# A change to a kernel

A Trainium2 kernel in Tile. Each change is traced through the code before it is run; then its result is given, and at the end why.

## The inputs

The reference program's inputs, by name, type and shape:

~~~text
x: float32 [2, 512, 1024]
ctx_4096: float32 [2, 1024, 1024]
L0_attn_Wq: float32 [1024, 1024]
L0_attn_Wk: float32 [1024, 256]
L0_attn_Wv: float32 [1024, 256]
L0_attn_Wo: float32 [1024, 1024]
L0_xattn_x1_scale: float32 [1]
L0_xattn_x1_zp: float32 [1]
L0_xattn_x2_scale: float32 [1]
L0_xattn_x2_zp: float32 [1]
L0_ffn_weight: float32 [1024, 1024]
L0_ffn_bias: float32 [1024]
~~~

## The kernel

This version passes the check below.

~~~python
from contextlib import ExitStack
import math
import concourse.bass as bass
import concourse.tile as tile
from concourse import mybir
from concourse.masks import make_identity
from concourse._compat import with_exitstack
F32 = mybir.dt.float32
F16 = mybir.dt.float16
BF16 = mybir.dt.bfloat16
I32 = mybir.dt.int32
I16 = mybir.dt.int16
U8 = mybir.dt.uint8
AF = mybir.ActivationFunctionType
ALU = mybir.AluOpType
AX = mybir.AxisListType
PSUM = bass.MemoryType.PSUM
ET = mybir.EngineType
ORDERED = {ET.PE, ET.Activation, ET.DVE, ET.Pool}
B, T, D = 2, 512, 1024
T_ = T
LEAD = 5
ZERO, LN0, LN1, LNP, LNQ = 51.0, 2.5, 18.0, 3.3, 3.4
V0T = (22, 24, 26, 28)
XT = (-9, -8, -7, -6)
V1T = (39, 43, 47, 50)
WD = 1.05
ZB = 36
MB = -12
LNH = (1, 0)
NS = 12
AW, R0, RA, RH, RL = 8.0, 8.9, 11.6, 12.8, 13.9
TB, TC = 19.0, 35.0
SPL, TRN, ROW = 11.3, 12.2, 12.5
PVT = (9.6, 10.8, 12.2, 13.0)
ADD = ((1, 13.0), (2, 15.9), (3, 18.0))
SUM = 21.3
FIN = (22.0, 22.7, 25.0, 26.0, 28.0, 28.9, 30.0)
NT = T // 128
KT = D // 128
NH, NKV, HD = 32, 8, 32
GS = NH // NKV
EPS = 1e-5
NEG = -3.0e38
@with_exitstack
def layer_kernel(
    ctx: ExitStack,
    tc: tile.TileContext,
    x: bass.AP,
    cx: bass.AP,
    wq: bass.AP,
    wk: bass.AP,
    wv: bass.AP,
    wo: bass.AP,
    s1: bass.AP,
    z1: bass.AP,
    s2: bass.AP,
    z2: bass.AP,
    fwt: bass.AP,
    fb: bass.AP,
    cosd: bass.AP,
    sind: bass.AP,
    out: bass.AP,
):
    nc = tc.nc
    V, A, G, PE = nc.vector, nc.scalar, nc.gpsimd, nc.tensor
    A.preload_act_table_set("natural_log_exp_and_others")
    cnt = [0]
    def mk(pool, shape, dt, tag, **k):
        cnt[0] += 1
        return pool.tile(list(shape), dt, tag=tag, name=f"{tag}_{cnt[0]}", **k)
    const = ctx.enter_context(tc.tile_pool(name="const", bufs=1))
    small = ctx.enter_context(tc.tile_pool(name="small", bufs=4))
    big = ctx.enter_context(tc.tile_pool(name="big", bufs=1))
    ps_s = ctx.enter_context(tc.tile_pool(name="ps_s", bufs=2, space=PSUM))
    ps_t = ctx.enter_context(tc.tile_pool(name="ps_t", bufs=2, space=PSUM))
    ps_v = ctx.enter_context(tc.tile_pool(name="ps_v", bufs=3, space=PSUM))
    ps_a = ctx.enter_context(tc.tile_pool(name="ps_a", bufs=1, space=PSUM))
    rawp = ctx.enter_context(tc.tile_pool(name="rawp", bufs=4))
    wp = ctx.enter_context(tc.tile_pool(name="wp", bufs=6))
    identf = mk(const, [128, 128], F32, "identf")
    make_identity(nc, identf)
    ident16 = mk(const, [128, 128], F16, "ident16")
    V.tensor_copy(ident16, identf)
    identb = mk(const, [128, 128], BF16, "identb")
    V.tensor_copy(identb, identf)
    ones = mk(const, [128, 128], F32, "ones")
    V.memset(ones, 1.0)
    onesb = mk(const, [128, 128], BF16, "onesb")
    V.memset(onesb, 1.0)
    nmask = mk(const, [128, 128], BF16, "nmask")
    V.memset(nmask, 0.0)
    G.affine_select(nmask, nmask, pattern=[[-1, 128]], compare_op=ALU.is_ge, fill=NEG, base=0, channel_multiplier=1)
    cosb = mk(const, [128, T], F32, "cosb")
    sinb = mk(const, [128, T], F32, "sinb")
    ctxT = [mk(big, [128, 2, KT, T], F16, f"ctx{b}") for b in range(B)]
    def rstd_of(mv, n=128):
        v = mk(small, [128, 1], F32, "rs_v")
        V.tensor_scalar(v, mv[:, 1:2], EPS, None, ALU.add)
        ln = mk(small, [128, 1], F32, "rs_ln")
        A.activation(ln, v, AF.Ln)
        y = mk(small, [128, 1], F32, "rs_y")
        A.activation(y, ln, AF.Exp, scale=-0.5)
        t = mk(small, [128, 1], F32, "rs_t")
        V.tensor_tensor(t, y, y, ALU.mult)
        V.scalar_tensor_tensor(t, t, -0.5, v, ALU.mult, ALU.mult)
        r = mk(small, [128, 1], F32, "rs_r")
        V.scalar_tensor_tensor(r, t, 1.5, y, ALU.add, ALU.mult)
        return r
    def stats(xt):
        st = mk(small, [128, 2, 6], F32, "bnst")
        for i in range(2):
            V.bn_stats(st[:, i, :], xt[:, i * 512:(i + 1) * 512])
        mv = mk(small, [128, 2], F32, "bnmv")
        V.bn_aggr(mv, st)
        return mv, rstd_of(mv)
    def wload(src):
        sv = src.rearrange("(k p) n -> p k n", p=128)
        raws = []
        for h in range(2):
            raw = mk(rawp, [128, 4, 256], F32, "raw")
            nc.sync.dma_start(out=raw, in_=sv[:, 4 * h:4 * h + 4, :])
            raws.append(raw)
        return raws
    def wsplit_at(T, src, wf, done, n=128, dt=1.0, eng=None, lo_t=None, lead=5.0):
        st = {}
        kk = 512 // n
        np_ = KT // kk
        def load():
            if n == 256:
                st["raws"] = wload(src())
            else:
                raw = mk(rawp, [128, KT, n], F32, "raw")
                nc.sync.dma_start(out=raw, in_=src().rearrange("(k p) n -> p k n", p=128))
                st["raws"] = [raw]
        def raw_(i):
            m = np_ // len(st["raws"])
            return st["raws"][i // m][:, (i % m) * kk:(i % m + 1) * kk, :]
        def out_(j, i):
            return st["w"][j][:, i * kk:(i + 1) * kk, :]
        def square(i):
            if i == 0:
                st["w"] = wf()
                st["ss"] = mk(small, [128, np_], F32, f"w_ss{np_}", bufs=2)
            A.activation(out_(0, i), raw_(i), AF.Square, accum_out=st["ss"][:, i:i + 1])
        def total():
            st["tot"] = mk(ps_s, [128, 512], F32, "s")
            PE.matmul(st["tot"][:, 0:np_], lhsT=ones, rhs=st["ss"], start=True, stop=True)
        def clamp():
            n2 = st["n2"] = mk(small, [128, 1], F32, "w_n2", bufs=2)
            V.tensor_reduce(n2, st["tot"][:, 0:np_], AX.X, ALU.add)
            V.tensor_scalar(n2, n2, 1e-36, 1e38, ALU.max, ALU.min)
        def root():
            ln = mk(small, [128, 1], F32, "w_ln", bufs=2)
            A.activation(ln, st["n2"], AF.Ln)
            st["p"] = mk(small, [128, 1], F32, "w_p", bufs=2)
            A.activation(st["p"], ln, AF.Exp, scale=-0.5)
        def power():
            cnt[0] += 1
            p2 = st["p2"] = const.tile([128, 1], F32, tag=f"w_p2_{cnt[0]}", name=f"w_p2_{cnt[0]}")
            V.tensor_scalar(p2.bitcast(I32), st["p"].bitcast(I32), 0x7F800000, None, ALU.bitwise_and)
            st["sg"] = mk(small, [128, 1], F32, "w_sg", bufs=2)
            V.tensor_scalar(st["sg"], p2, 16384.0, None, ALU.mult)
            done(p2)
        def high(i):
            if eng is None:
                A.activation(out_(0, i), raw_(i), AF.Copy, scale=st["sg"])
            elif eng is V:
                V.tensor_scalar(out_(0, i), raw_(i), st["sg"], None, ALU.mult)
            else:
                G.tensor_scalar(raw_(i), raw_(i), st["sg"], 1.0, ALU.mult, ALU.mult)
                V.tensor_copy(out_(0, i), raw_(i))
        def low(i):
            if eng is G:
                G.tensor_tensor(out_(1, i), raw_(i), out_(0, i), ALU.subtract)
            else:
                V.scalar_tensor_tensor(out_(1, i), raw_(i), st["sg"], out_(0, i), ALU.mult, ALU.subtract)
        at_(T - lead, load)
        for i in range(np_):
            at_(T + dt * i, lambda i=i: square(i))
        e = T + dt * (np_ - 1)
        at_(e + dt + 0.4, total)
        at_(e + dt + 0.6, clamp)
        at_(e + dt + 0.9, root)
        at_(e + dt + 1.2, power)
        for i in range(np_):
            at_(e + dt + 1.5 + dt * i, lambda i=i: high(i))
            at_(e + dt + 2.1 + dt * i if lo_t is None else lo_t[i], lambda i=i: low(i))
    def mm3(ps, wh, wl, ah, al, kt, nk, wside):
        pairs = ((wh, ah), (wl, ah), (wh, al)) if wside else ((ah, wh), (al, wh), (ah, wl))
        for i, (l, r) in enumerate(pairs):
            PE.matmul(ps, lhsT=l, rhs=r, start=(kt == 0 and i == 0), stop=(kt == nk - 1 and i == 2))
    ev = []
    def at_(t, fn):
        ev.append((t, len(ev), fn))
    def flush(end=None):
        todo = sorted((e for e in ev if end is None or e[0] < end), key=lambda v: v[:2])
        ev[:] = [e for e in ev if end is not None and e[0] >= end]
        for _, _, fn in todo:
            fn()
    woT = []
    so = [None] * 4
    def wo_prep(T, h, c, lo_t=None):
        n = 2 * h + c
        cs = slice(c * 256, (c + 1) * 256)
        def half():
            if len(woT) == h:
                woT.append(mk(xnp, [128, 2, KT, 512], F16, "big16"))
            return woT[h][:, 0, :, cs], woT[h][:, 1, :, cs]
        def done(p):
            s = so[n] = const.tile([128, 1], F32, tag=f"so{n}", name=f"so{n}")
            V.tensor_tensor(s, p, wsc["v"], ALU.mult)
            V.reciprocal(s, s)
            V.tensor_scalar(s, s, 2.0 ** -24, None, ALU.mult)
        wsplit_at(T, lambda: wo[:, n * 256:(n + 1) * 256], half, done, n=256, lo_t=lo_t)
    wsc = {}
    sc = mk(const, [128, 4], F32, "sc")
    inv = mk(const, [128, 2], F32, "inv")
    cc = mk(const, [128, 2], F32, "cc")
    cu = mk(const, [128, 2], U8, "cu")
    rr = mk(const, [128, 2], F32, "rr")
    ncc = mk(const, [128, 2], F32, "ncc")
    s12 = mk(const, [128, 4], F32, "s12")
    def scalars():
        for i, a in enumerate((s1, z1, s2, z2)):
            nc.sync.dma_start(out=sc[:, i:i + 1], in_=a.partition_broadcast(128))
        for i in range(2):
            V.reciprocal(inv[:, i:i + 1], sc[:, 2 * i:2 * i + 1])
            V.tensor_copy(cu[:, i:i + 1], sc[:, 2 * i + 1:2 * i + 2])
            V.tensor_copy(cc[:, i:i + 1], cu[:, i:i + 1])
            V.tensor_tensor(rr[:, i:i + 1], sc[:, 2 * i + 1:2 * i + 2], cc[:, i:i + 1], ALU.subtract)
        V.tensor_scalar(ncc, cc, -1.0, None, ALU.mult)
        V.tensor_tensor(s12[:, 0:1], sc[:, 0:1], sc[:, 2:3], ALU.mult)
        V.scalar_tensor_tensor(s12[:, 1:2], rr[:, 0:1], -1.0, s12[:, 0:1], ALU.mult, ALU.mult)
        V.scalar_tensor_tensor(s12[:, 2:3], rr[:, 1:2], -1.0, s12[:, 0:1], ALU.mult, ALU.mult)
        V.tensor_tensor(s12[:, 3:4], rr[:, 0:1], rr[:, 1:2], ALU.mult)
        V.scalar_tensor_tensor(s12[:, 3:4], s12[:, 3:4], float(D), s12[:, 0:1], ALU.mult, ALU.mult)
    NTI = B * NT
    x2s = {}
    tl_st = [{} for _ in range(NTI)]
    def wo_half(i, h, T=None, pool=None, tag="v", wd=WD):
        b, tt = divmod(i, NT)
        st = tl_st[i]
        cols = slice(tt * 128, (tt + 1) * 128)
        pool = ps_v if pool is None else pool
        def begin():
            if h == 0:
                if b == 0:
                    st["x1"] = mk(wp, [128, D], F32, "w_hl")
                else:
                    if tt == 0:
                        x2s[b] = mk(big, [128, NT, D], F32, "ctx0")
                    st["x1"] = x2s[b][:, tt, :]
                nc.sync.dma_start(out=st["x1"], in_=x[b, cols, :])
        def mm(k):
            if k == 0:
                st["ps", h] = mk(pool, [128, 512], F32, tag)
            mm3(st["ps", h], woT[h][:, 0, k, :], woT[h][:, 1, k, :], ctxT[b][:, 0, k, cols], ctxT[b][:, 1, k, cols], k, KT, False)
        def evac():
            for j in range(2):
                js = slice(h * 512 + j * 256, h * 512 + (j + 1) * 256)
                V.scalar_tensor_tensor(st["x1"][:, js], st["ps", h][:, j * 256:(j + 1) * 256], so[2 * h + j], st["x1"][:, js], ALU.mult, ALU.add)
        if T is None:
            begin()
            for k in range(KT):
                mm(k)
            evac()
            return
        at_(T - 4, begin)
        for k in range(KT):
            at_(T + wd * k, lambda k=k: mm(k))
        at_(T + wd * KT, evac)
    def t_wo(i):
        b, tt = divmod(i, NT)
        st = tl_st[i]
        if "x1" not in st:
            for h in range(2):
                wo_half(i, h)
        st["rt"] = mk(const, [128, 1], F32, f"rt{i}")
        mv, r = stats(st["x1"])
        a1 = mk(small, [128, 2], F32, "a1")
        V.tensor_tensor(a1[:, 0:1], r, inv[:, 0:1], ALU.mult)
        V.tensor_tensor(a1[:, 1:2], mv[:, 0:1], a1[:, 0:1], ALU.mult)
        V.tensor_tensor(a1[:, 1:2], sc[:, 1:2], a1[:, 1:2], ALU.subtract)
        q1u = mk(t1, [128, D], U8, "q8", bufs=2)
        V.tensor_scalar(q1u, st["x1"], a1[:, 0:1], a1[:, 1:2], ALU.mult, ALU.add)
        q1 = mk(t1, [128, D], BF16, "q16", bufs=2)
        rs = mk(small, [128, 1], F32, "rsum")
        A.activation(q1, q1u, AF.Identity, bias=ncc[:, 0:1], accum_out=rs)
        V.tensor_scalar(st["rt"], rs, s12[:, 2:3], s12[:, 3:4], ALU.mult, ALU.add)
        tp = mk(ps_s, [128, KT, 128], BF16, "s")
        for k in range(KT):
            PE.transpose(tp[:, k, :], q1[:, k * 128:(k + 1) * 128], identb)
        if i % 2 == 0:
            st["q1T2"] = mk(wp, [128, 2, KT, 128], BF16, "w_hl")
        st["q1T"] = tl_st[i - i % 2]["q1T2"][:, i % 2]
        A.activation(st["q1T"], tp, AF.Copy)
    xnp = ctx.enter_context(tc.tile_pool(name="xnp", bufs=2))
    with ExitStack() as at:
        kvp = at.enter_context(tc.tile_pool(name="kvp", bufs=1))
        qsp = at.enter_context(tc.tile_pool(name="qsp", bufs=4))
        rp = at.enter_context(tc.tile_pool(name="rp", bufs=2))
        pp = at.enter_context(tc.tile_pool(name="pp", bufs=2))
        kst = mk(kvp, [98, B, NKV, T], F16, "kst")
        vt = mk(kvp, [128, B, NT, NKV * HD], F32, "vt")
        xn = {}
        xts = {}
        def x_load(j):
            xt = xts[j] = mk(pp, [128, D], F32, "p1", bufs=2) if j % 4 < 2 else mk(qsp, [128, D], F32, "qst")
            b, tt = divmod(j, NT)
            nc.sync.dma_start(out=xt, in_=x[b, tt * 128:(tt + 1) * 128, :])
        def ln_at(T, b, tt):
            j = b * NT + tt
            cols = slice(tt * 128, (tt + 1) * 128)
            st = {}
            def a():
                if tt == 0:
                    xn[b] = mk(xnp, [128, 2, KT, T_], F16, "big16")
                s = mk(small, [128, 2, 6], F32, "bnst")
                for i in range(2):
                    V.bn_stats(s[:, i, :], xts[j][:, i * 512:(i + 1) * 512])
                st["mv"] = mk(small, [128, 2], F32, "bnmv")
                V.bn_aggr(st["mv"], s)
                st["v"] = mk(small, [128, 1], F32, "rs_v")
                V.tensor_scalar(st["v"], st["mv"][:, 1:2], EPS, None, ALU.add)
            def b_():
                ln = mk(small, [128, 1], F32, "rs_ln")
                A.activation(ln, st["v"], AF.Ln)
                st["y"] = mk(small, [128, 1], F32, "rs_y")
                A.activation(st["y"], ln, AF.Exp, scale=-0.5)
            def c():
                y, v = st["y"], st["v"]
                t = mk(small, [128, 1], F32, "rs_t")
                V.tensor_tensor(t, y, y, ALU.mult)
                V.scalar_tensor_tensor(t, t, -0.5, v, ALU.mult, ALU.mult)
                r = mk(small, [128, 1], F32, "rs_r")
                V.scalar_tensor_tensor(r, t, 1.5, y, ALU.add, ALU.mult)
                st["r"] = mk(small, [128, 1], F32, "r10")
                V.tensor_scalar(st["r"], r, 1024.0, None, ALU.mult)
            def d():
                V.tensor_scalar(xts[j], xts[j], st["mv"][:, 0:1], st["r"], ALU.subtract, ALU.mult)
            def e():
                st["hi"] = mk(rp, [128, D], F16, ("ro_n", "ro_y")[tt % 2], bufs=1)
                if LNH[b]:
                    A.copy(st["hi"], xts[j])
                else:
                    V.tensor_copy(st["hi"], xts[j])
            def f():
                st["lo"] = mk(pp, [128, D], F16, ("p2", "p3")[tt % 2], bufs=1)
                G.tensor_tensor(st["lo"], xts[j], st["hi"], ALU.subtract)
            def g(n):
                st["tp", n] = mk(ps_t, [128, KT, 128], F16, "t")
                for k in range(KT):
                    PE.transpose(st["tp", n][:, k, :], st[n][:, k * 128:(k + 1) * 128], ident16)
            def h(n):
                if n == "hi":
                    A.activation(xn[b][:, 0, :, cols], st["tp", n], AF.Copy)
                else:
                    V.tensor_copy(xn[b][:, 1, :, cols], st["tp", n])
            for t, fn in ((0, a), (1.4, b_), (1.6, c), (2.1, d), (2.75, e), (3.3, f), (3.4, lambda: g("hi")), (4.8, lambda: h("hi")), (5.2, lambda: g("lo")), (7.4, lambda: h("lo"))):
                at_(T + t, fn)
        def rope_mul(ps, st, i):
            if i == 0:
                st["u"] = mk(rp, [128, T_], F32, "ro_u")
                st["t"] = mk(rp, [128, T_], F32, "ro_s")
            u, t = st["u"], st["t"]
            if i == 0:
                V.tensor_tensor(t[0:64, :], ps[64:128, :], sinb[64:128, :], ALU.mult)
            elif i == 1:
                V.tensor_tensor(t[64:128, :], ps[0:64, :], sinb[0:64, :], ALU.mult)
            else:
                V.tensor_tensor(u, ps, cosb, ALU.mult)
        def rope_add(st):
            G.tensor_tensor(st["u"], st["u"], st["t"], ALU.add)
        def rope_hi(st):
            st["hl"] = mk(rp, [128, 2, T], F16, "ro_hl")
            A.copy(st["hl"][:, 0, :], st["u"])
        def rope_lo(st):
            V.tensor_tensor(st["hl"][:, 1, :], st["u"], st["hl"][:, 0, :], ALU.subtract)
        def proj_at(T, dt, b, wf, pool, tag, fin, sp=1.0, steps=None):
            st = {}
            def piece(k, i):
                if k == 0 and i == 0:
                    st["ps"] = mk(pool, [128, 512], F32, tag)
                w = wf()
                l = w[0 if i != 1 else 1][:, k, :]
                r = xn[b][:, 0 if i < 2 else 1, k, :]
                PE.matmul(st["ps"], lhsT=l, rhs=r, start=(k == 0 and i == 0), stop=(k == KT - 1 and i == 2))
            def tile_(tt):
                if tt == 0:
                    st["ps"] = mk(pool, [128, 512], F32, tag)
                w = wf()
                ts = slice(tt * 128, (tt + 1) * 128)
                for k in range(KT):
                    mm3(st["ps"][:, ts], w[0][:, k, :], w[1][:, k, :], xn[b][:, 0, k, ts], xn[b][:, 1, k, ts], k, KT, True)
            if steps:
                for tt, t in enumerate(steps):
                    at_(t, lambda tt=tt: tile_(tt))
                T = steps[-1] + 1.1 - dt * KT
            else:
                for k in range(KT):
                    for i in range(3):
                        at_(T + dt * (k + i / 3), lambda k=k, i=i: piece(k, i))
            e = T + dt * KT - AW
            for i in range(3):
                at_(e + R0 + sp * i, lambda i=i: rope_mul(st["ps"], st, i))
            d = 2 * (sp - 1)
            at_(e + d + RA, lambda: rope_add(st))
            at_(e + d + RH, lambda: rope_hi(st))
            at_(e + d + RL, lambda: rope_lo(st))
            at_(e + d + RL + 0.1, lambda: fin(st["hl"]))
        def kproj_at(T, dt, b, c, sp=1.0, steps=None):
            def fin(hl):
                gs = slice(4 * c, 4 * c + 4)
                for j in range(3):
                    nc.sync.dma_start(out=kst[32 * j:32 * j + 32, b, gs, :], in_=hl[:, j // 2, :])
            proj_at(T, dt, b, lambda: W["k", c], ps_v, "v", fin, sp, steps)
        def stage_a(T, dt, u, sp=1.0, steps=None):
            g, b = units[u]
            def fin(hl):
                qst = un[u]["qst"] = mk(qsp, [98, GS, T_], F16, "qst")
                for j in range(3):
                    nc.sync.dma_start(out=qst[32 * j:32 * j + 32, :, :], in_=hl[:, j % 2, :])
            proj_at(T, dt, b, lambda: W[g], ps_a, "a", fin, sp, steps)
        def vproj_at(T, b, tt):
            st = {}
            def mm():
                st["ps"] = mk(ps_v, [128, 512], F32, "v")
                for k in range(KT):
                    cols = slice(tt * 128, (tt + 1) * 128)
                    mm3(st["ps"][:, 0:256], W["v"][0][:, k, :], W["v"][1][:, k, :], xn[b][:, 0, k, cols], xn[b][:, 1, k, cols], k, KT, False)
            at_(T, mm)
            at_(T + 2.2, lambda: A.activation(vt[:, b, tt, :], st["ps"][:, 0:256], AF.Copy, scale=2.0 ** -14))
        def stage_b(T, u, sp=1.0):
            g, b = units[u]
            st = un[u]
            st["nm"] = None
            def tile_(j, qt, n, per, h0):
                if j == 0:
                    st["nm"] = mk(small, [128, GS, NT], F32, "nm")
                ps = st["s", j] = mk(ps_s, [128, 512], F32, "s")
                pv = ps[:, 0:per * n].rearrange("p (h n) -> p h n", n=n)
                for h in range(per):
                    PE.matmul(pv[:, h, :], lhsT=st["qst"][0:96, h0 + h, qt * 128:(qt + 1) * 128], rhs=kst[0:96, b, g, 0:n], start=True, stop=False)
                    PE.matmul(pv[:, h, n - 128:n], lhsT=identb, rhs=nmask, start=False, stop=True)
            def reduce_(j, qt, n, per, h0):
                pv = st["s", j][:, 0:per * n].rearrange("p (h n) -> p h n", n=n)
                V.tensor_reduce(st["nm"][:, h0:h0 + per, qt], pv, AX.X, ALU.max, negate=True)
            def split():
                nm = st["nm"].rearrange("p a b -> p (a b)")
                r = st["r"] = mk(small, [128, 2, GS * NT], F16, "rhl")
                V.tensor_scalar(r[:, 0, :], nm, 2.0 ** -15, None, ALU.mult)
                V.scalar_tensor_tensor(r[:, 1, :], nm, 2.0 ** -15, r[:, 0, :], ALU.mult, ALU.subtract)
            def turn():
                st["tp"] = mk(ps_s, [128, 128], F16, "s")
                PE.transpose(st["tp"][0:32, :], st["r"].rearrange("p a b -> p (a b)"), ident16)
            def rows():
                rt = mk(small, [32, 128], F16, "rt")
                A.copy(rt, st["tp"][0:32, :])
                nc.sync.dma_start(out=st["qst"][96:98, :, :], in_=rt)
            j = 0
            for qt in (3, 2, 1, 0):
                n = 128 * (qt + 1)
                per = 512 // n if qt < 2 else 1
                for h0 in range(0, GS, per):
                    a = (j, qt, n, per, h0)
                    at_(T + sp * j, lambda a=a: tile_(*a))
                    at_(T + sp * j + 0.5, lambda a=a: reduce_(*a))
                    j += 1
            e = T + (sp - 1) * j
            at_(e + SPL, split)
            at_(e + TRN, turn)
            at_(e + ROW, rows)
        def stage_c(T, u):
            g, b = units[u]
            st = un[u]
            def tile_(j, kc, q0, n, per, h0):
                ps = st["t", j] = mk(ps_t, [128, 512], F32, "t")
                sv = ps[:, 0:per * n].rearrange("p (h n) -> p h n", n=n)
                for h in range(per):
                    PE.matmul(sv[:, h, :], lhsT=kst[0:98, b, g, q0:q0 + 128], rhs=st["qst"][0:98, h0 + h, q0:T_], start=True, stop=True)
            def exp_(j, kc, q0, n, per, h0):
                if h0 == 0:
                    st["p", kc] = mk(pp, [128, GS, n], F32, f"p{kc}", bufs=2 if kc < 2 else 1)
                sv = st["t", j][:, 0:per * n].rearrange("p (h n) -> p h n", n=n)
                A.activation(st["p", kc][:, h0:h0 + per, :], sv, AF.Exp, scale=W[g, "c"])
            def select(kc):
                d = st["p", kc][:, :, 0:128]
                G.affine_select(d, d, pattern=[[0, GS], [1, 128]], compare_op=ALU.is_ge, fill=0.0, base=0, channel_multiplier=-1)
            def pv(kc):
                q0 = 128 * kc
                if kc == 0:
                    st["pv"] = mk(ps_v, [128, 512], F32, "v")
                for h in range(GS):
                    PE.matmul(st["pv"][32 * h:32 * h + 32, q0:T_], lhsT=vt[:, b, kc, 32 * g:32 * g + 32], rhs=st["p", kc][:, h, :],
                              start=(kc == 0), stop=(kc == NT - 1), tile_position=(0, 32 * h))
            def add(kc):
                q0 = 128 * kc
                G.tensor_tensor(st["p", 0][:, :, q0:T_], st["p", 0][:, :, q0:T_], st["p", kc], ALU.add)
            def sums():
                st["sp"] = mk(ps_v, [128, 512], F32, "v")
                for h in range(GS):
                    PE.matmul(st["sp"][32 * h:32 * h + 32, :], lhsT=ones[:, 0:32], rhs=st["p", 0][:, h, :], start=True, stop=True, tile_position=(0, 32 * h))
            def inv_a():
                st["cn"] = mk(rp, [128, 512], F32, "ro_n", bufs=1)
                A.activation(st["cn"], st["sp"], AF.Ln)
            def inv_b():
                st["y"] = mk(rp, [128, 512], F32, "ro_y", bufs=1)
                A.activation(st["y"], st["cn"], AF.Exp, scale=-1.0)
            def n1():
                V.tensor_tensor(st["cn"], st["sp"], st["y"], ALU.mult)
            def n2():
                V.scalar_tensor_tensor(st["y"], st["cn"], -2.0, st["y"], ALU.add, ALU.mult)
            def n3():
                V.scalar_tensor_tensor(st["cn"], st["pv"], -1.0, st["y"], ALU.mult, ALU.mult)
            def hi_():
                A.copy(ctxT[b][:, 0, g, :], st["cn"])
            def lo_():
                V.tensor_tensor(ctxT[b][:, 1, g, :], st["cn"], ctxT[b][:, 0, g, :], ALU.subtract)
            j = 0
            for kc in range(NT):
                q0 = 128 * kc
                n = T_ - q0
                per = 512 // n if kc > 1 else 1
                for h0 in range(0, GS, per):
                    a = (j, kc, q0, n, per, h0)
                    at_(T + j + 0.6, lambda a=a: tile_(*a))
                    at_(T + j + 0.9, lambda a=a: exp_(*a))
                    j += 1
            for kc, t in enumerate((4.3, 8.3, 10.3, 11.3)):
                at_(T + t, lambda kc=kc: select(kc))
            for kc, t in enumerate(PVT):
                at_(T + t, lambda kc=kc: pv(kc))
            for kc, t in ADD:
                at_(T + t, lambda kc=kc: add(kc))
            at_(T + SUM, sums)
            for d, fn in zip(FIN, (inv_a, inv_b, n1, n2, n3, hi_, lo_)):
                at_(T + d, fn)
        units = [(g, 0) for g in range(LEAD)]
        for g in range(NKV):
            units.append((g, 1))
            if g + LEAD < NKV:
                units.append((g + LEAD, 0))
        un = [{} for _ in units]
        NU = len(units)
        W = {}
        VE = None
        def v_split(T, **k):
            def tile_():
                w = mk(pp, [128, 2, KT, 256], F16, "p0")
                W["v"] = (w[:, 0], w[:, 1])
                return W["v"]
            def done(p):
                wsc["v"] = p
            wsplit_at(T, lambda: wv, tile_, done, n=256, **k)
        def k_split(T, c, **k):
            def tile_():
                if c == 0:
                    W["k"] = mk(pp, [128, 2, 2, KT, 128], F16, "p0")
                W["k", c] = (W["k"][:, c, 0], W["k"][:, c, 1])
                return W["k", c]
            def done(p):
                wsc["k", c] = p
            wsplit_at(T, lambda: wk[:, c * 128:(c + 1) * 128], tile_, done, **k)
        def q_split(T, g, **k):
            def tile_():
                w = mk(wp, [128, 2, KT, 128], F16, "w_hl")
                W[g] = (w[:, 0], w[:, 1])
                return W[g]
            def done(pq):
                cs = const.tile([128, 1], F32, tag=f"cs{g}", name=f"cs{g}")
                t = mk(small, [128, 1], F32, "cst")
                V.tensor_tensor(t, pq, wsc["k", g // 4], ALU.mult)
                V.reciprocal(cs, t)
                V.tensor_scalar(cs, cs, 2.0 ** -20 / math.sqrt(HD), None, ALU.mult)
                W[g, "c"] = cs
            wsplit_at(T, lambda: wq[:, g * 128:(g + 1) * 128], tile_, done, **k)
        Z = -ZERO
        for j in range(NT):
            at_(Z + XT[j], lambda j=j: x_load(j))
            at_(Z + 9 + 2 * j, lambda j=j: x_load(j + NT))
        def tables():
            nc.sync.dma_start(out=cosb, in_=cosd)
            nc.sync.dma_start(out=sinb, in_=sind)
        at_(Z - 5, tables)
        for b in range(B):
            for i in range(2):
                at_(Z + 25 + 2.5 * (2 * b + i), lambda b=b, i=i: G.memset(kst[96:98, b, 4 * i:4 * i + 4], 32768.0))
        for tt in range(NT):
            ln_at(Z + LN0 + LNP * tt, 0, tt)
            ln_at(Z + LN1 + LNQ * tt, 1, tt)
        k_split(Z + 3, 0, dt=0.5, lead=11.5)
        q_split(Z + 5, 0, dt=0.5, lead=12.5)
        v_split(Z + 10, dt=0.5, lead=14.5, eng=VE)
        q_split(Z + 20, 1, dt=0.5, eng=G, lead=8)
        k_split(Z + 26, 1, dt=0.5, eng=G, lead=8)
        q_split(Z + 30, 2, dt=0.5, eng=G, lead=8)
        for tt, t in enumerate(V0T):
            vproj_at(Z + t, 0, tt)
        for tt, t in enumerate(V1T):
            vproj_at(Z + t, 1, tt)
        kproj_at(0, 0.55, 0, 0, 0.5, [Z + LN0 + LNP * tt + 8.3 for tt in range(NT)])
        stage_a(0, 0.55, 0, 0.5, [Z + LN0 + LNP * tt + 8.4 for tt in range(NT)])
        stage_a(Z + 32.6, 0.55, 1, 0.5)
        stage_b(Z + ZB, 0, 0.62)
        kproj_at(Z + 37.4, 0.55, 0, 1, 0.5)
        stage_a(Z + 42, 0.55, 2, 0.5)
        kproj_at(Z + 47, 0.55, 1, 0, 0.5)
        kproj_at(-3, 0.6, 1, 1, 0.5)
        q_split(Z + 34, 3, dt=0.5, eng=G, lead=8)
        q_split(Z + 38, 4, dt=0.5, eng=G, lead=8)
        for g in range(5, NKV):
            u = units.index((g, 0))
            q_split(NS * u - TC - 10 + 0.2, g, lo_t=(NS * u - TC - 5, NS * u - TC - 4))
        for u in range(NU):
            stage_c(NS * u, u)
            if u:
                stage_b(NS * u - TC + TB + (2 if u == 1 else 0), u)
            if u > 2:
                stage_a(NS * u - TC, AW / 8, u)
        e0 = NS * units.index((NKV - 1, 0)) - TC + AW
        wo_prep(e0 + 4.2, 0, 0, lo_t=(e0 + 12, e0 + 13, e0 + 15, e0 + 17))
        wo_prep(e0 + 16.2, 0, 1, lo_t=(e0 + 24, e0 + 25, e0 + 27, e0 + 29))
        e1 = NS * (NU - 1) - TC + AW
        wo_prep(e1 + 4.2, 1, 0, lo_t=(e1 + 15, e1 + 18, e1 + 20, e1 + 22))
        wo_prep(e1 + 14.2, 1, 1, lo_t=(e1 + 27, e1 + 30, e1 + 32, e1 + 34))
        for tt in range(NT):
            wo_half(tt, 0, e1 + 3.5 + 8.9 * tt, ps_a, "a")
        for tt in range(NT):
            wo_half(tt, 1, NS * NU + 1.5 + 4.6 * tt, ps_a, "a", 0.55)
        flush(MB)
        ms = tc.manual_schedule(engines=ORDERED)
        ms.__enter__()
        flush()
        ms.__exit__(None, None, None)
    scalars()
    t1 = ctx.enter_context(tc.tile_pool(name="t1", bufs=1, reuse_waits="tile"))
    tl = ctx.enter_context(tc.tile_pool(name="tl", bufs=1, reuse_waits="tile"))
    t2 = ctx.enter_context(tc.tile_pool(name="t2", bufs=1, reuse_waits="tile"))
    q2 = []
    colt = []
    def q2_prep(b, part):
        if part == 0:
            q2.append(mk(tl, [128, KT, D], BF16, f"q2_{b}"))
        q = q2[b]
        for c in (2 * part, 2 * part + 1):
            cs = slice(c * 256, (c + 1) * 256)
            for h, raw in enumerate(wload(cx[b][:, cs])):
                u = mk(t2, [128, 4, 256], U8, "cv", bufs=2)
                V.tensor_scalar(u, raw, inv[:, 1:2], sc[:, 3:4], ALU.mult, ALU.add)
                if h:
                    A.activation(q[:, 4 * h:4 * h + 4, cs], u, AF.Identity, bias=ncc[:, 1:2])
                else:
                    G.tensor_scalar(q[:, 4 * h:4 * h + 4, cs], u, ncc[:, 1:2], 1.0, ALU.add, ALU.mult)
    def q2_cols(b):
        ct = mk(tl, [128, D], F32, "colt")
        colt.append(ct)
        for h in range(2):
            hs = slice(h * 512, (h + 1) * 512)
            ps = mk(ps_a, [128, 512], F32, "a")
            for k in range(KT):
                PE.matmul(ps, lhsT=onesb, rhs=q2[b][:, k, hs], start=(k == 0), stop=(k == KT - 1))
            A.activation(ct[:, hs], ps, AF.Copy, scale=s12[:, 1:2])
    fw = mk(tl, [128, KT, D], F16, "fw")
    bq = mk(tl, [128, D], I16, "bq")
    wmx = mk(const, [128, 2, KT], F32, "wmx")
    xmx = mk(const, [128, 2, NTI], F32, "xmx")
    lim = mk(const, [128, 2], F32, "lim")
    def over(v, scale, bias, dst, i):
        for j in range(2):
            d = mk(t2, list(v.shape), BF16, "junk")
            A.activation(d, v, AF.Relu, bias=bias, scale=scale if j == 0 else -scale, accum_out=dst[:, j, i:i + 1])
    def fw_prep(part):
        if part == 0:
            V.memset(lim[:, 0:1], -63.0)
            V.memset(lim[:, 1:2], -2048.0)
            fbt = mk(rawp, [128, D], F32, "raw")
            nc.sync.dma_start(out=fbt, in_=fb.partition_broadcast(128))
            V.tensor_scalar(bq, fbt, 256.0, None, ALU.mult)
        for c in (2 * part, 2 * part + 1):
            cs = slice(c * 256, (c + 1) * 256)
            for h, raw in enumerate(wload(fwt[:, cs])):
                w16 = mk(t2, [128, 4, 256], I16, "cw", bufs=2)
                V.tensor_scalar(w16, raw, 256.0, None, ALU.mult)
                over(raw, 256.0, lim[:, 0:1], wmx, 2 * c + h)
                if h:
                    A.copy(fw[:, 4 * h:4 * h + 4, cs], w16)
                else:
                    G.tensor_copy(fw[:, 4 * h:4 * h + 4, cs], w16)
    def t_xa(i):
        b, tt = divmod(i, NT)
        st = tl_st[i]
        if i == 0:
            x2s[b] = mk(tl, [128, NT, D], F32, "x2s0")
        x2 = st["x2"] = x2s[b][:, tt, :]
        G.tensor_scalar(st["x1"], st["x1"], st["rt"], 1.0, ALU.add, ALU.mult)
        G.tensor_tensor(st["x1"], st["x1"], colt[b], ALU.add)
        for h in range(2):
            hs = slice(h * 512, (h + 1) * 512)
            ps = mk(ps_t, [128, 512], F32, "t")
            for k in range(KT):
                PE.matmul(ps, lhsT=st["q1T"][:, k, :], rhs=q2[b][:, k, hs], start=(k == 0), stop=(k == KT - 1))
            V.scalar_tensor_tensor(x2[:, hs], ps, s12[:, 0:1], st["x1"][:, hs], ALU.mult, ALU.add)
        mv, r = stats(x2)
        r8 = mk(small, [128, 1], F32, "r8")
        V.tensor_scalar(r8, r, 256.0, None, ALU.mult)
        xq = mk(t1, [128, D], I16, "q8", bufs=2)
        V.tensor_scalar(xq, x2, mv[:, 0:1], r8, ALU.subtract, ALU.mult)
        xf = mk(t1, [128, D], F16, "q16", bufs=2)
        A.copy(xf, xq)
        tp = mk(ps_s, [128, KT, 128], F16, "s")
        for k in range(KT):
            PE.transpose(tp[:, k, :], xf[:, k * 128:(k + 1) * 128], ident16)
        st["xqT"] = mk(t2, [128, KT, 128], F16, "xqT", bufs=2)
        A.activation(st["xqT"], tp, AF.Copy)
        over(xq, 1.0, lim[:, 1:2], xmx, i)
    def t_ffn(i):
        b, tt = divmod(i, NT)
        st = tl_st[i]
        ot = mk(rawp, [128, D], F32, "raw")
        for h in range(2):
            hs = slice(h * 512, (h + 1) * 512)
            ps = mk(ps_v, [128, 512], F32, "v") if h else mk(ps_a, [128, 512], F32, "a")
            for k in range(KT):
                PE.matmul(ps, lhsT=st["xqT"][:, k, :], rhs=fw[:, k, hs], start=(k == 0), stop=(k == KT - 1))
            o1 = mk(t2, [128, 512], I16, "o1", bufs=2)
            A.activation(o1, ps, AF.Copy, scale=2.0 ** -8, bias=-255.0 / 512.0)
            V.tensor_tensor(o1, o1, bq[:, hs], ALU.add)
            V.scalar_tensor_tensor(ot[:, hs], o1, 2.0 ** -8, st["x2"][:, hs], ALU.mult, ALU.add)
            if i == NTI - 1:
                nc.sync.dma_start(out=out[b, tt * 128:(tt + 1) * 128, hs], in_=ot[:, hs])
        if i < NTI - 1:
            nc.sync.dma_start(out=out[b, tt * 128:(tt + 1) * 128, :], in_=ot)
    q2_prep(0, 0)
    q2_prep(0, 1)
    for i in range(4):
        t_wo(i)
    q2_cols(0)
    t_wo(4)
    fw_prep(0)
    t_xa(0)
    t_wo(5)
    fw_prep(1)
    t_xa(1)
    t_wo(6)
    q2_prep(1, 0)
    t_xa(2)
    t_ffn(0)
    t_wo(7)
    q2_prep(1, 1)
    t_xa(3)
    t_ffn(1)
    q2_cols(1)
    for i in range(4, NTI + 2):
        if i < NTI:
            t_xa(i)
        t_ffn(i - 2)
    fl = mk(small, [128, 2], F32, "fl")
    V.tensor_reduce(fl[:, 0:1], wmx, AX.XY, ALU.max)
    V.tensor_reduce(fl[:, 1:2], xmx, AX.XY, ALU.max)
    V.tensor_scalar(fl, fl, 0.0, None, ALU.is_gt)
    fp = mk(ps_a, [128, 512], F32, "a")
    PE.matmul(fp[:, 0:2], lhsT=ones, rhs=fl, start=True, stop=True)
    fi = mk(small, [128, 1], I32, "fi")
    fs = mk(small, [128, 1], F32, "fs")
    V.tensor_reduce(fs, fp[:, 0:2], AX.X, ALU.add)
    V.tensor_copy(fi, fs)
    wide = nc.values_load(fi[0:1, 0:1], min_val=0, max_val=256)
    with tc.If(wide > 0):
        wh = mk(tl, [128, KT, D], BF16, "q2_0")
        wl = mk(tl, [128, KT, D], BF16, "q2_1")
        sA = mk(xnp, [128, 8, 512], F32, "big16")
        sB = mk(xnp, [128, 4, D], BF16, "big16")
        def wrap24(v, t, n=24):
            m = 2.0 ** n
            V.tensor_scalar(t, v, m / 2, -m, ALU.is_ge, ALU.mult)
            V.tensor_tensor(v, v, t, ALU.add)
            V.tensor_scalar(t, v, -m / 2, m, ALU.is_lt, ALU.mult)
            V.tensor_tensor(v, v, t, ALU.add)
        for c in range(4):
            cs = slice(c * 256, (c + 1) * 256)
            for h, raw in enumerate(wload(fwt[:, cs])):
                w16 = mk(t1, [128, D], I16, "q8", bufs=2)
                V.tensor_scalar(w16, raw.rearrange("p a b -> p (a b)"), 256.0, None, ALU.mult)
                ks = slice(4 * h, 4 * h + 4)
                r = mk(t2, [128, D], I16, "cw", bufs=2)
                V.tensor_scalar(r, w16, 2.0 ** -8, None, ALU.mult)
                rv_, wv_ = r.rearrange("p (a b) -> p a b", b=256), w16.rearrange("p (a b) -> p a b", b=256)
                V.tensor_copy(wh[:, ks, cs], rv_)
                V.scalar_tensor_tensor(wl[:, ks, cs], rv_, -256.0, wv_, ALU.mult, ALU.add)
        for i in range(NTI):
            b, tt = divmod(i, NT)
            x2 = x2s[b][:, tt, :]
            mv, r = stats(x2)
            r8 = mk(small, [128, 1], F32, "r8")
            V.tensor_scalar(r8, r, 256.0, None, ALU.mult)
            xq = mk(t1, [128, D], I16, "q8", bufs=2)
            V.tensor_scalar(xq, x2, mv[:, 0:1], r8, ALU.subtract, ALU.mult)
            xr_ = mk(t2, [128, D], I16, "cw", bufs=2)
            V.tensor_scalar(xr_, xq, 2.0 ** -8, None, ALU.mult)
            V.tensor_copy(sB[:, 0, :], xr_)
            V.scalar_tensor_tensor(sB[:, 1, :], xr_, -256.0, xq, ALU.mult, ALU.add)
            for j in range(2):
                tp = mk(ps_s, [128, KT, 128], BF16, "s")
                for k in range(KT):
                    PE.transpose(tp[:, k, :], sB[:, j, k * 128:(k + 1) * 128], identb)
                A.activation(sB[:, 2 + j, :], tp.rearrange("p a b -> p (a b)"), AF.Copy)
            ot = mk(rawp, [128, D], F32, "raw")
            for h in range(2):
                hs = slice(h * 512, (h + 1) * 512)
                acc = []
                for n, (j, w) in enumerate(((0, wh), (0, wl), (1, wh), (1, wl))):
                    ps = mk(ps_v, [128, 512], F32, "v") if n < 2 else mk(ps_t, [128, 512], F32, "t")
                    for k in range(KT):
                        PE.matmul(ps, lhsT=sB[:, 2 + j, k * 128:(k + 1) * 128], rhs=w[:, k, hs], start=(k == 0), stop=(k == KT - 1))
                    acc.append(ps)
                S, L, t, d = sA[:, 0, :], sA[:, 1, :], sA[:, 2, :], sA[:, 3, :]
                ri = sA[:, 4, :].bitcast(I32)
                V.tensor_scalar(ri, acc[0], 2.0 ** -16, None, ALU.mult)
                V.tensor_copy(S, ri)
                V.scalar_tensor_tensor(S, S, -65536.0, acc[0], ALU.mult, ALU.add)
                wrap24(S, t, 16)
                V.scalar_tensor_tensor(S, S, 256.0, acc[1], ALU.mult, ALU.add)
                wrap24(S, t)
                V.tensor_copy(L, acc[2])
                wrap24(L, t)
                V.tensor_tensor(S, S, L, ALU.add)
                wrap24(S, t)
                V.tensor_scalar(ri, acc[3], 2.0 ** -8, None, ALU.mult)
                V.tensor_copy(L, ri)
                V.scalar_tensor_tensor(d, L, -256.0, acc[3], ALU.mult, ALU.add)
                V.tensor_scalar(d, d, 0.0, None, ALU.is_lt)
                V.tensor_tensor(L, L, d, ALU.subtract)
                V.tensor_tensor(S, S, L, ALU.add)
                wrap24(S, t)
                o1 = mk(t2, [128, 512], I16, "o1", bufs=2)
                V.tensor_copy(o1, S)
                V.tensor_tensor(o1, o1, bq[:, hs], ALU.add)
                V.scalar_tensor_tensor(ot[:, hs], o1, 2.0 ** -8, x2[:, hs], ALU.mult, ALU.add)
            nc.sync.dma_start(out=out[b, tt * 128:(tt + 1) * 128, :], in_=ot)
def kernel(**inputs):
    import numpy as np
    import concourse.bacc as bacc
    from concourse.bass_utils import run_bass_kernel_spmd as run
    inv_freq = (np.float32(1.0) / np.power(np.float32(500000.0), np.arange(0, HD, 2, dtype=np.float32) / np.float32(HD))).astype(np.float32)
    freqs = (np.arange(T, dtype=np.float32)[:, None] * inv_freq[None, :]).astype(np.float32)
    cos = np.cos(freqs).T.astype(np.float32)
    sin = np.sin(freqs).T.astype(np.float32)
    down = np.float32(2.0 ** -14)
    cos_t = np.repeat(np.concatenate([cos, cos], 0), 4, axis=0) * down
    sin_t = np.repeat(np.concatenate([sin, -sin], 0), 4, axis=0) * down
    by_dim = lambda w: np.ascontiguousarray(np.asarray(w).reshape(D, -1, 4, HD).transpose(0, 1, 3, 2).reshape(D, -1))
    f = lambda n: np.ascontiguousarray(inputs[n])
    arrs = [
        ("x", f("x")), ("ctx", f("ctx_4096")), ("wq", by_dim(inputs["L0_attn_Wq"])), ("wk", by_dim(inputs["L0_attn_Wk"])), ("wv", f("L0_attn_Wv")),
        ("wo", f("L0_attn_Wo")), ("s1", f("L0_xattn_x1_scale")), ("z1", f("L0_xattn_x1_zp")), ("s2", f("L0_xattn_x2_scale")),
        ("z2", f("L0_xattn_x2_zp")), ("fwt", np.ascontiguousarray(np.asarray(inputs["L0_ffn_weight"]).T)), ("fb", f("L0_ffn_bias")),
        ("cos", cos_t), ("sin", sin_t),
    ]
    nc = bacc.Bacc("TRN2", target_bir_lowering=False, num_devices=1)
    arrays, args = {}, []
    for n, a in arrs:
        arrays[f"in_{n}_dram"] = a
        args.append(nc.dram_tensor(f"in_{n}_dram", a.shape, mybir.dt.from_np(a.dtype), kind="ExternalInput").ap())
    args.append(nc.dram_tensor("out_0_dram", (B, T, D), F32, kind="ExternalOutput").ap())
    with tile.TileContext(nc, schedule_with_timeline_sim=True) as tc:
        layer_kernel(tc, *args)
    r = run(nc, [arrays], core_ids=[0])
    return r.results[0]["out_0_dram"]
~~~

## The check

Each version is built for the chip and then run in the instruction-level simulator with its race detector on. The run must end, and the outputs must be finite and agree with the reference within bounds. A version can fail by a data race, a semaphore race, a deadlock, NaN or inf, wrong values, a read of memory that it has not written, or a refusal by the build. The simulator fills memory that was never written with NaN and refuses most reads of bytes that still belong to an earlier tile. Tile gives a tile its slot at its first write; tiles of one tag take their slots in the order in which the code first writes them, while other ready work may be reordered; a deadlock over slots is found when the kernel is built.

## Change 1, to the kernel above

~~~diff
--- before.py
+++ after.py
@@ -27,6 +27,9 @@
 WD = 1.05
 ZB = 36
 MB = -12
+LAG = 2
+XFD = 4
+QF = 42
 LNH = (1, 0)
 NS = 12
 AW, R0, RA, RH, RL = 8.0, 8.9, 11.6, 12.8, 13.9
@@ -609,9 +612,10 @@
         kproj_at(-3, 0.6, 1, 1, 0.5)
         q_split(Z + 34, 3, dt=0.5, eng=G, lead=8)
         q_split(Z + 38, 4, dt=0.5, eng=G, lead=8)
-        for g in range(5, NKV):
+        q_split(Z + QF, 5, dt=0.5, eng=G, lead=8)
+        for g in range(6, NKV):
             u = units.index((g, 0))
-            q_split(NS * u - TC - 10 + 0.2, g, lo_t=(NS * u - TC - 5, NS * u - TC - 4))
+            q_split(NS * u - TC - 10 + 0.2, g, lo_t=(NS * u - TC - 4, NS * u - TC - 1))
         for u in range(NU):
             stage_c(NS * u, u)
             if u:
@@ -707,11 +711,16 @@
         xq = mk(t1, [128, D], I16, "q8", bufs=2)
         V.tensor_scalar(xq, x2, mv[:, 0:1], r8, ALU.subtract, ALU.mult)
         xf = mk(t1, [128, D], F16, "q16", bufs=2)
-        A.copy(xf, xq)
+        if i >= XFD:
+            V.tensor_copy(xf, xq)
+        else:
+            A.copy(xf, xq)
         tp = mk(ps_s, [128, KT, 128], F16, "s")
         for k in range(KT):
             PE.transpose(tp[:, k, :], xf[:, k * 128:(k + 1) * 128], ident16)
-        st["xqT"] = mk(t2, [128, KT, 128], F16, "xqT", bufs=2)
+        if i % 2 == 0:
+            st["xqT2"] = mk(wp, [128, 2, KT, 128], F16, "w_hl")
+        st["xqT"] = tl_st[i - i % 2]["xqT2"][:, i % 2]
         A.activation(st["xqT"], tp, AF.Copy)
         over(xq, 1.0, lim[:, 1:2], xmx, i)
     def t_ffn(i):
@@ -745,16 +754,16 @@
     t_wo(6)
     q2_prep(1, 0)
     t_xa(2)
-    t_ffn(0)
     t_wo(7)
     q2_prep(1, 1)
     t_xa(3)
-    t_ffn(1)
+    t_ffn(0)
     q2_cols(1)
-    for i in range(4, NTI + 2):
+    for i in range(4, NTI + LAG):
         if i < NTI:
             t_xa(i)
-        t_ffn(i - 2)
+        if i - LAG > 0:
+            t_ffn(i - LAG)
     fl = mk(small, [128, 2], F32, "fl")
     V.tensor_reduce(fl[:, 0:1], wmx, AX.XY, ALU.max)
     V.tensor_reduce(fl[:, 1:2], xmx, AX.XY, ALU.max)
~~~

### Trace

1. Hunks in order.
 - New constants: `LAG = 2`, `XFD = 4`, `QF = 42`.
 - `q_split` for g=5 leaves the loop and runs at Z+42 on G (`w_hl`, `raw`, `ps_s` "s", small tags). For g=6 and 7, `lo_t` moves.
 - In `t_xa`, for i ≥ 4, `xf` is written by V.
 - `xqT` moves from t2's own tag to pairs `xqT2` in `wp`, tag `w_hl` (6 slots).
 - In the tail, `t_ffn(0)` moves after `t_xa(3)`, the line `t_ffn(1)` goes, and the loop runs to `NTI + LAG` with the guard `if i - LAG > 0`.

2. q_split of g=5: are its names written before they are read? Z = -51, so T = -9 and the load is at -17, before `flush(MB)` at -12. With n=128, kk=4 and np_=2, the squares are at -9 and -8.5, total -7.6, clamp -7.4, power -6.8, high -6.5 and -6.0, low -5.9 and -5.4. `done` reads `wsc["k", 5 // 4]`, that is `wsc["k", 1]`, set by k_split(Z+26, 1) at -25+0.5+0.5+1.2 = -22.8. `W[5]` is next used by stage_a of unit 6 at 72-35 = 37. Every name exists in time.

3. Its raw slot: loads go k0 (-59.5), q0 (-58.5), v twice (-55.5), q1 (-39), k1 (-33), q2 (-29), q3 (-25), q4 (-21), q5 (-17). With four slots, q5 follows k1, whose last low is at -21.4. That release does not depend on q5.

4. Its PSUM slot: stage_b of unit 0 starts at -15 with sp 0.62 and 11 tiles. The last tile is at -8.8 and its reduce at -8.3. Total is at -7.6 and clamp reads it at -7.4; turn is at -6.98 and rows at -6.68. In the fixed order each "s" tile is read before a second later one is written, so two buffers suffice and no cycle appears on PE, V or A.

5. Its `w_hl` slot: W0 to W4 plus W5 make six, exactly the slots. W6's first write is at 96-35-10+0.2 = 51.2. W0 is last read by stage_a of unit 5, (0,1), at 25 to 33, so it is free. W7 is at 75.2; W1 ends with unit 7 at 57. The x1 tiles begin at 152.5, 161.4, 170.3 and 179.2, after W2 to W5 end (units 9, 11, 12 and 13, the last from 121 to 129). That closes.

6. G's scaling: `G.tensor_scalar(raw_(i), raw_(i), st["sg"], 1.0, ...)` works on SBUF only, with `sg` from V at -6.8, and Tile tracks the cross-engine dependency. GpSimd touches no PSUM here.

7. `lo_t` for g=6: u=8 gives lows at 57 and 60, highs at 54.7 and 55.7, and stage_a at 61. For g=7: lows 81 and 84, stage_a 85. Each low follows its high and precedes its reader. The next `w_sg` after q6 is q7's, above 75, after both lows; `sg` and `raw` are held until the lows have read them.

8. `V.tensor_copy(xf, xq)` converts int16 to fp16, SBUF to SBUF, and is legal on VectorE. Values beyond 2048 may round, exactly what `over` flags.

9. `xqT2` in `w_hl`: can the tail deadlock over six slots? First writes in code order after x1_0..x1_3 are q1T2(0), q1T2(2), q1T2(4), xqT2(0), q1T2(6), xqT2(2), xqT2(4), xqT2(6). After `t_wo(3)` all six are held: four x1 and two q1T2.
 - q1T2(4) needs x1_0, released when `t_xa(0)` writes x2. That part uses `colt`, `q2[0]`, q1T2(0) and `ps_t`, none of them behind the blocked write, so it can go ahead.
 - xqT2(0) needs x1_1, released by the x2 part of `t_xa(1)`, which needs `ps_t` (two banks) and no blocked tag.
 - q1T2(6) takes q1T2(0), free after the matmuls of `t_xa(1)`. xqT2(2) takes x1_2 after the x2 part of `t_xa(2)`.
 - xqT2(4) and xqT2(6) take x1_3 and q1T2(2) after `t_xa(3)`.
 The scheduled tail lies outside the manual schedule, so ready work may pass a stalled write. No release waits on its own successor.

10. Size: [128, 2, 8, 128] fp16 is 4096 bytes per partition, equal to the other `w_hl` tiles. The t2 tag disappears, so space shrinks. Odd i takes `tl_st[i - 1]["xqT2"]`, set one call earlier.

11. Tail calls by hand. Straight-line code now calls `t_xa` for 0, 1, 2, 3 and then `t_ffn(0)`. Loop range is 4 to 9.
 - i=4: `t_xa(4)`, 4-2 = 2 > 0, `t_ffn(2)`.
 - i=5: `t_xa(5)`, `t_ffn(3)`.
 - i=7: `t_xa(7)`, `t_ffn(5)`.
 - i=9: no `t_xa`, `t_ffn(7)`.
 The calls are 0, 2, 3, 4, 5, 6, 7. Where is `t_ffn(1)`? The old line is removed and the loop would produce it only at i=3, which is outside the range. The guard never does anything at LAG = 2.

12. What follows: tile 1 is b=0, tt=1, and its only fast-path store is `nc.sync.dma_start(out=out[b, tt * 128:(tt + 1) * 128, :], in_=ot)` inside `t_ffn(1)`. So out[0, 128:256, :] is never written there. The other writer is the block under `tc.If(wide > 0)`, which stores all eight tiles. It runs only if some |256·w| exceeds 63 or some |xq| exceeds 2048, meaning a weight above about 0.25 or a normalised value above 8. The inputs are not printed; ordinary ones do not reach this.

13. Could anything fail earlier? The unread second half of xqT2(0) is written and merely unused; its release needs only its accessors. `colt` (one slot) is rewritten by `q2_cols(1)` after `t_xa(3)`, as it must be.

14. Weighing: no build refusal, slot cycle or race was found. The missing `t_ffn(1)` is certain on every schedule when the wide branch is not taken. Those 128 output rows keep the simulator's fill for unwritten memory, which is NaN, and no instruction reads them, so the failure would show in the output check as non-finite values. Had the output been zero-filled it would be wrong values instead, a lesser possibility. The forecast is NaN in the output.

Verdict before the run: it produces NaN or inf (chance of passing: 3 in 100).

### Result

The version produced NaN or inf.

~~~text
output 0 (2, 512, 1024): relative error nan (under 2e-2 is asked for); farthest at (0, 128, 0): nan for -14.535911560058594; 131072 of 1048576 elements are not finite
~~~

## Trying a fix

Steps 11 and 12 found it: 131072 is 128 × 1024, the rows of the missing `t_ffn(1)`, beginning at (0, 128, 0). A repair must call it once; `LAG = 3` starts the loop at 1, keeping the moved calls, whereas restoring the line would undo one.

~~~diff
--- before.py
+++ after.py
@@ -28,5 +28,5 @@
 ZB = 36
 MB = -12
-LAG = 2
+LAG = 3
 XFD = 4
 QF = 42
~~~

The loop now runs i from 4 to 10 and calls `t_ffn` for 1 to 7, after `t_ffn(0)`, so all eight tiles are stored once. The longer lag keeps the `xqT2` pairs alive longer, but the last `w_hl` tiles wait only for `x1` and `q1T2` tiles, never for a `t_ffn`. The non-finite count matches the missing tile exactly, so the other rows were finite; wrong values among them remain a small risk. Chance of passing: 93 in 100.

The patched version passed the check.

The run confirms that `LAG = 3` cures the fault: `t_ffn` now runs once for each tile. It does not prove the other hunks singly, and the patched version was not run on a chip. The patch keeps every moved call and gives up only the value 2. The guard `if i - LAG > 0` still skips nothing at 3; at 4 it would skip the repeated `t_ffn(0)`.

## Why change 1 failed

The deciding rule comes from the code: on the path without the wide block, each tile's output store sits in its own `t_ffn` call, so every index from 0 to 7 needs one. Before the change the explicit `t_ffn(0)` and `t_ffn(1)` plus `t_ffn(i - 2)` covered them. A chip would be harmed as well, since no instruction on this path writes those rows, which would hold whatever DRAM held (not run).

The trace in hindsight. Step 11 decided it, by listing the calls, and step 12 named the rows; both hold. The result settles two doubts: the wide branch of step 12 did not store the tile, and step 14's zero-filled alternative did not occur. The failing version was built and ran to its end, so step 9's finding of no slot cycle holds for it, and the patched version passed with the longer lag too. The slot assignments in step 9, such as "q1T2(6) takes q1T2(0)", rested on a guess about which freed slot is picked; the messages do not show them.

To carry over. When a change to a software-pipelined loop moves or removes peeled calls, or alters the lag or the loop's bounds, list the index of every call, peeled and looped, and check that no tile whose output store sits in the call is missing, and that a tile listed twice is meant to be.
